# A change to a kernel

A Trainium2 kernel in Tile for eight cores. Each change is traced through the code before it is run; then its result is given, and at the end why.

## The inputs

From the reference program:

~~~python
kernel_name = 'mk_adj_preln_d2_adj_r2_1492f6'
_drawn_inputs = setup_float32
def setup_float32(seed: int=0):
    np.random.seed(seed)
    _w = jnp.asarray
    def _rec_inputs():
        import jax
        import jax.numpy as jnp
        _gk = jax.random.key(0)
        x = -0.0005207 + 1.001 * jax.random.normal(jax.random.fold_in(_gk, 1), (8192, 128), jnp.float32)
        _a = jax.random.bernoulli(jax.random.fold_in(_gk, 2), 0.000244141, (8192, 8192))
        _a = jnp.logical_or(_a, jnp.swapaxes(_a, -1, -2))
        _a = jnp.logical_or(_a, jnp.eye(8192, dtype=bool))
        _af = _a.astype(jnp.float32)
        adj = _af
        return (x, adj)
    x, adj = _rec_inputs()
    def _L0_gnn_setup():
        import jax, jax.numpy as jnp
        import numpy as np
        NEG_INF = -9000000000000000.0
        ALPHA = 0.2
        key = jax.random.key(0)
        ks = jax.random.split(key, 8)
        N, F = (4096, 128)
        h = jax.random.normal(ks[0], (N, F), dtype=jnp.float32)
        adj = jax.random.randint(ks[1], (N, N), 0, 2).astype(jnp.float32)
        W = jax.random.normal(ks[2], (F, F), dtype=jnp.float32) * 0.05
        a = jax.random.normal(ks[3], (2 * F, 1), dtype=jnp.float32) * 0.05
        w_ih = jax.random.normal(ks[4], (3 * F, F), dtype=jnp.float32) * 0.05
        w_hh = jax.random.normal(ks[5], (3 * F, F), dtype=jnp.float32) * 0.05
        b_ih = jax.random.normal(ks[6], (3 * F,), dtype=jnp.float32) * 0.05
        b_hh = jax.random.normal(ks[7], (3 * F,), dtype=jnp.float32) * 0.05
        return {'h': h, 'adj': adj, 'W': W, 'a': a, 'w_ih': w_ih, 'w_hh': w_hh, 'b_ih': b_ih, 'b_hh': b_hh}
    _L0_gnn_all = _L0_gnn_setup()
    _L0_gnn_in = {k: v for k, v in _L0_gnn_all.items() if k in ('W', 'a', 'w_ih', 'w_hh', 'b_ih', 'b_hh')}
    del _L0_gnn_all
    def _L1_gnn_setup():
        import jax, jax.numpy as jnp
        import numpy as np
        N_NODES = 8192
        D_FEAT = 128
        key = jax.random.key(0)
        k1, k2, k3 = jax.random.split(key, 3)
        x = jax.random.normal(k1, (N_NODES, D_FEAT), dtype=jnp.float32)
        adj_matrix = jax.random.uniform(k2, (N_NODES, N_NODES), dtype=jnp.float32) / N_NODES
        W = jax.random.normal(k3, (D_FEAT, D_FEAT), dtype=jnp.float32) / np.sqrt(D_FEAT)
        b = jnp.zeros((D_FEAT,), dtype=jnp.float32)
        return {'x': x, 'adj_matrix': adj_matrix, 'W': W, 'b': b}
    _L1_gnn_all = _L1_gnn_setup()
    _L1_gnn_in = {k: v for k, v in _L1_gnn_all.items() if k in ('W', 'b')}
    del _L1_gnn_all
    return {'x': x, 'adj': adj, 'L0_gnn_W': _L0_gnn_in['W'], 'L0_gnn_a': _L0_gnn_in['a'], 'L0_gnn_w_ih': _L0_gnn_in['w_ih'], 'L0_gnn_w_hh': _L0_gnn_in['w_hh'], 'L0_gnn_b_ih': _L0_gnn_in['b_ih'], 'L0_gnn_b_hh': _L0_gnn_in['b_hh'], 'L1_gnn_W': _L1_gnn_in['W'], 'L1_gnn_b': _L1_gnn_in['b']}
def setup_float32(seed=0):
    import zlib
    import numpy as np
    out = dict(_drawn_inputs(seed))
    spreads = {'L1_gnn_b': (0.0, 0.1)}
    factors = {'L0_gnn_a': 8.0, 'L0_gnn_b_hh': 4.693}
    for name, (base, spread) in spreads.items():
        noise = np.random.default_rng([zlib.crc32(name.encode()), seed]).standard_normal(out[name].shape)
        drawn = base * np.exp(spread * noise) if base else spread * noise
        out[name] = jnp.asarray(drawn.astype(out[name].dtype))
    for name, factor in factors.items():
        out[name] = (out[name] * factor).astype(out[name].dtype)
    return out
def setup_inputs():
    return {k: jnp.asarray(v).astype(jnp.bfloat16) for k, v in setup_float32(0).items()}
~~~

## The kernel

This version passes the check below.

~~~python
from concourse import mybir
import concourse.bass as bass
NC_ALL = ("core_a", "core_b", "hbm")
GROUPS = [list(range(8))]
A = mybir.AluOpType
F = mybir.ActivationFunctionType
BF = mybir.dt.bfloat16
F32 = mybir.dt.float32
I32 = mybir.dt.int32
ET = mybir.EngineType
AG = "R p f -> S p R f"
PW = 132
LIM = 36.0
LEAD = 8
def input_shard_spec():
    return {"x": (NC_ALL, None), "adj": (NC_ALL, None)}
def kernel(tc, ins, outs):
    with tc.manual_schedule(engines={ET.PE, ET.Activation, ET.DVE, ET.Pool, ET.SP}):
        body(tc, ins, outs)
def body(tc, ins, outs):
    nc = tc.nc
    out = outs[0]
    V, S, P, G = nc.vector, nc.scalar, nc.tensor, nc.gpsimd
    adj = ins["adj"].rearrange("(h p t) c -> h p t c", h=2, p=128, t=4)
    with tc.sbuf_pool(name="cst", bufs=1) as cst, \
            tc.sbuf_pool(name="stg", bufs=3) as stg, \
            tc.sbuf_pool(name="wrk", bufs=1) as wrk, \
            tc.sbuf_pool(name="xp", bufs=4) as xp, \
            tc.sbuf_pool(name="mp", bufs=2) as mp, \
            tc.sbuf_pool(name="tp", bufs=1) as tpool, \
            tc.psum_pool(name="pt", bufs=2) as ppt, \
            tc.psum_pool(name="pa", bufs=1) as ppa, \
            tc.psum_pool(name="pm", bufs=2) as ppm:
        def misc(name):
            return ppm.tile([128, 512], F32, name=name, tag="misc")
        order = [(hj, R) for hj in range(2) for R in range(8)]
        chs, pTs, Ts, Xs = {}, {}, {}, {}
        def load(n):
            if n >= 32:
                return
            h, (hj, R) = n // 16, order[n % 16]
            ch = stg.tile([128, 4, 512], BF, name="ch")
            chs[n] = ch
            c0 = R * 1024 + hj * 512
            nc.sync.dma_start(out=ch[:], in_=adj[h][:, :, c0:c0 + 512])
        def trans(n):
            pT = ppt.tile([128, 4, 512], BF, name="pT")
            pTs[n] = pT
            for tj in range(4):
                for t in range(4):
                    P.transpose(pT[:, tj, t * 128:(t + 1) * 128], chs[n][:, t, tj:tj + 509:4], ident[:])
        def evac(n, eng="act"):
            T = tpool.tile([128, 4, 512], BF, name=f"T{n}", tag=f"T{n}")
            Ts[n // 16, order[n % 16]] = T
            if eng == "act":
                S.activation(T[:], pTs[n][:], F.Copy)
            else:
                V.tensor_scalar(out=T[:].rearrange("p a b -> p (a b)").bitcast(I32), in0=pTs[n][:].rearrange("p a b -> p (a b)").bitcast(I32),
                                scalar1=0, scalar2=None, op0=A.bitwise_or)
        def front(n):
            if n < 32:
                trans(n)
                evac(n)
                load(n + 3)
        Ms = {}
        WHOLE = (15, 31)
        def mask(n):
            T = Ts[n // 16, order[n % 16]]
            M = tpool.tile([128, 4, 512], BF, name=f"M{n}", tag=f"T{24 + n}") if n < 6 else mp.tile([128, 4, 512], BF, name="M")
            V.tensor_scalar(out=M[:], in0=T[:], scalar1=0.0, scalar2=None, op0=A.is_gt)
            Ms[n] = M
        def weigh(n):
            h, (hj, R) = n // 16, order[n % 16]
            X = xp.tile([128, 4, 512], BF, name="X")
            Xs[n] = X
            if n not in Ms:
                mask(n)
            M = Ms[n]
            for tj in (2, 3, 0, 1):
                c = R * 4 + tj
                V.tensor_scalar(out=X[:, tj, :], in0=rho[:, h, :], scalar1=rall[:, hj, c:c + 1], scalar2=1.0, op0=A.mult, op1=A.max)
                if tj == 3 and n not in WHOLE:
                    G.tensor_tensor(out=X[:, 2:4, :], in0=X[:, 2:4, :], in1=M[:, 2:4, :], op=A.mult)
            w = 4 if n in WHOLE else 2
            V.tensor_tensor(out=X[:, 0:w, :], in0=X[:, 0:w, :], in1=M[:, 0:w, :], op=A.mult)
        accs = {}
        def mm(n, tjs):
            if not 0 <= n < 32:
                return
            h, (hj, R) = n // 16, order[n % 16]
            for tj in tjs:
                for t in range(4):
                    P.matmul(accs[h][:, t // 2, (t % 2) * PW:(t % 2) * PW + 129],
                             lhsT=Xs[n][:, tj, t * 128:(t + 1) * 128],
                             rhs=whv[:, hj, R, tj, 0:129],
                             start=(n % 16 == 0 and tj == 0 and t % 2 == 0), stop=(n % 16 == 15 and tj == 3),
                             skip_group_check=True)
        xt = cst.tile([128, 2, 4, 128], BF, name="xt")
        xv = ins["x"].rearrange("(h p t) d -> h p t d", h=2, p=128, t=4)
        nc.sync.dma_start(out=xt[:, 0], in_=xv[0])
        wnat0 = cst.tile([128, 128], BF, name="wnat0")
        wnat = tpool.tile([128, 8, 128], BF, name="wnat", tag="T30")
        nc.scalar.dma_start(out=wnat0[:], in_=ins["L0_gnn_W"][:, :])
        avec = cst.tile([128, 2], BF, name="avec")
        nc.scalar.dma_start(out=avec[:], in_=ins["L0_gnn_a"].rearrange("(k f) o -> f (k o)", k=2))
        nc.sync.dma_start(out=xt[:, 1], in_=xv[1])
        for n in range(3):
            load(n)
        idf = cst.tile([128, 128], F32, name="idf")
        V.memset(idf[:], 0.0)
        G.affine_select(out=idf[:], in_=idf[:], pattern=[[-1, 128]], compare_op=A.not_equal, fill=1.0, base=0, channel_multiplier=1)
        nhalf = cst.tile([128, 8], F32, name="nhalf")
        V.memset(nhalf[:], -0.5)
        ones2 = cst.tile([2, 128], BF, name="ones2")
        V.memset(ones2[:], 1.0)
        bias = cst.tile([2, 512], BF, name="bias")
        V.memset(bias[:], 0.0)
        pays = [cst.tile([128, 4, PW], BF, name=f"pay{hj}") for hj in range(2)]
        for p in pays:
            V.memset(p[:, :, 129], 0.0)
        ident = cst.tile([128, 128], BF, name="ident")
        V.tensor_copy(ident[:], idf[:])
        b1row = cst.tile([1, 128], BF, name="b1row")
        wh = cst.tile([128, 2, 8, 4 * PW], BF, name="wh")
        whv = wh[:].rearrange("p h r (k f) -> p h r k f", f=PW)
        def stats(src, ntile, pre):
            st = wrk.tile([128, ntile, 6], F32, name=pre + "st")
            for k in range(ntile):
                V.bn_stats(out=st[:, k, :], in_=src(k))
            return stats_b(st, ntile, pre)
        def stats_a(h):
            st = wrk.tile([128, 4, 6], F32, name=f"a{h}st")
            for k in range(4):
                V.bn_stats(out=st[:, k, :], in_=xt[:, h, k, :])
            return st, 4, f"a{h}"
        def stats_b(st, ntile, pre):
            mv = wrk.tile([128, ntile, 2], F32, name=pre + "mv")
            rs = wrk.tile([128, ntile], F32, name=pre + "rs")
            for k in range(ntile):
                V.bn_aggr(out=mv[:, k, :], in_=st[:, k, :])
            V.tensor_scalar(out=rs[:], in0=mv[:, :, 1], scalar1=1e-5, scalar2=None, op0=A.add)
            G.tensor_tensor(out=rs[:], in0=rs[:], in1=nhalf[:, 0:ntile], op=A.pow)
            return mv, rs
        xf = xt[:].rearrange("p h t d -> p (h t) d")
        hn = cst.tile([128, 8, 128], BF, name="hn")
        hT = cst.tile([128, 8, 128], BF, name="hT")
        wT = cst.tile([128, 8, 128], BF, name="wT")
        wmat = cst.tile([128, 130], BF, name="wmat")
        wsb = cst.tile([128, 128], BF, name="wsb")
        rho = cst.tile([128, 2, 512], BF, name="rho")
        rall = cst.tile([128, 2, 32], F32, name="rall")
        dl = cst.tile([128, 2, 4], F32, name="dl")
        def norm(h, mv, rs):
            for t in range(4):
                V.tensor_scalar(out=hn[:, 4 * h + t, :], in0=xf[:, 4 * h + t, :], scalar1=mv[:, t, 0:1], scalar2=rs[:, t:t + 1], op0=A.subtract, op1=A.mult)
        def flip(h):
            px = misc("px")
            pv = px[:, 0:256].bitcast(BF).rearrange("p (k i) -> p k i", k=4)
            for t in range(4):
                P.transpose(pv[:, t, :], hn[:, 4 * h + t, :], ident[:])
            V.tensor_scalar(out=hT[:, 4 * h:4 * h + 4, :], in0=pv, scalar1=0.0, scalar2=None, op0=A.max)
        def project(hj):
            pay = pays[hj]
            pwh = ppa.tile([128, 2, 512], F32, name="pwh", tag="acc")
            for t in range(4):
                P.matmul(pwh[:, t // 2, (t % 2) * 130:(t % 2) * 130 + 130], lhsT=hT[:, 4 * hj + t, :], rhs=wmat[:], start=t % 2 == 0, stop=True, skip_group_check=True)
            v = pwh[:, :, 0:260].rearrange("p b (k f) -> p b k f", f=130)
            pv = pay[:].rearrange("p (b k) f -> p b k f", b=2)
            dv = dl[:, hj, :].rearrange("p (b k) -> p b k", b=2)
            V.tensor_scalar(out=dv, in0=v[:, :, :, 129], scalar1=-LIM, scalar2=LIM, op0=A.max, op1=A.min)
            S.activation(dv, dv, F.Exp, scale=0.2)
            V.tensor_copy(pv[:, :, :, 130], v[:, :, :, 129])
            V.tensor_tensor(out=pv[:, :, :, 131], in0=v[:, :, :, 129], in1=pv[:, :, :, 130], op=A.subtract)
            V.tensor_copy(pay[:, :, 128], dl[:, hj, :])
            for b in range(2):
                V.tensor_tensor(out=pv[:, b, :, 0:128], in0=v[:, b, :, 0:128], in1=dv[:, b, :].unsqueeze(2).to_broadcast([128, 2, 128]), op=A.mult)
        def rows(h):
            pr = misc("pr")
            P.matmul(pr[:], lhsT=wsb[:], rhs=hT[:, 4 * h:4 * h + 4, :], start=True, stop=True)
            S.activation(rho[:, h, :], pr[:], F.Exp, scale=0.8)
            V.tensor_scalar(out=rho[:, h, :], in0=rho[:, h, :], scalar1=3.2e12, scalar2=None, op0=A.min)
        def cols(hj):
            whc = wh[:, hj].rearrange("p r (k f) -> p (r k) f", f=PW)
            V.tensor_tensor(out=rall[:, hj, :], in0=whc[:, :, 130], in1=whc[:, :, 131], op=A.add)
            V.tensor_scalar(out=rall[:, hj, :], in0=rall[:, hj, :], scalar1=-LIM, scalar2=LIM, op0=A.max, op1=A.min)
            S.activation(rall[:, hj, :], rall[:, hj, :], F.Exp, scale=0.8)
        pw = misc("pw")
        pwv = pw[:].bitcast(BF).rearrange("p (k i) -> p k i", k=8)
        P.transpose(pwv[:, 0, :], wnat0[:], ident[:])
        S.copy(wT[:, 0, :], pwv[:, 0, :])
        stt0 = stats_a(0)
        mv0, rs0 = stats_b(*stt0)
        V.tensor_copy(wmat[:, 0:128], wnat0[:])
        pwa = misc("pwa")
        P.matmul(pwa[:, 0:2], lhsT=wT[:, 0, :], rhs=avec[:], start=True, stop=True)
        S.copy(wmat[:, 128:130], pwa[:, 0:2])
        S.copy(wsb[:], pwa[:, 0:1].to_broadcast([128, 128]))
        stt1 = stats_a(1)
        norm(0, mv0, rs0)
        mv1, rs1 = stats_b(*stt1)
        flip(0)
        trans(0)
        evac(0)
        load(3)
        project(0)
        norm(1, mv1, rs1)
        flip(1)
        with tc.collective(replica_groups=GROUPS, shared_outs=[wh[:, 0], wh[:, 1]], sems=2) as cc:
            for hj in range(2):
                if hj == 1:
                    project(1)
                inc = cc.remote_dma_broadcast_einops(wh[:, hj], pays[hj][:].rearrange("p k f -> p (k f)"), remote_sem=cc.sems[hj], repeat=AG)
                cc.wait_inc(cc.sems[hj], inc, acquire=[wh[:, hj]])
        rows(0)
        for n in (1, 2):
            trans(n)
            evac(n)
            load(n + 3)
        mask(0)
        trans(3)
        evac(3, "dve")
        load(6)
        mask(1)
        V.tensor_scalar(out=hn[:], in0=hn[:], scalar1=0.0, scalar2=None, op0=A.max)
        trans(4)
        evac(4)
        load(7)
        mask(2)
        trans(5)
        evac(5, "dve")
        load(8)
        cols(0)
        rows(1)
        for n in (3, 5, 4):
            mask(n)
        front(6)
        front(7)
        b_ih = ins["L0_gnn_b_ih"].rearrange("(o n) -> o n", o=1)
        b_hh = ins["L0_gnn_b_hh"].rearrange("(o n) -> o n", o=1)
        w1T = wT[:, 1, :]
        wihT = wT[:, 2:5, :].rearrange("p g e -> p (g e)")
        whhT = wT[:, 5:8, :].rearrange("p g e -> p (g e)")
        b1b = cst.tile([128, 128], F32, name="b1b")
        def late_loads():
            nc.sync.dma_start(out=wnat[:, 1, :], in_=ins["L1_gnn_W"][:, :])
            nc.sync.dma_start(out=wnat[:, 2:5, :], in_=ins["L0_gnn_w_ih"].rearrange("(g e) f -> e g f", g=3))
            nc.sync.dma_start(out=wnat[:, 5:8, :], in_=ins["L0_gnn_w_hh"].rearrange("(g e) f -> e g f", g=3))
            nc.sync.dma_start(out=bias[0:1, 0:384], in_=b_ih)
            nc.sync.dma_start(out=bias[1:2, 0:256], in_=b_hh[:, 0:256])
            nc.sync.dma_start(out=bias[1:2, 384:512], in_=b_hh[:, 256:384])
            nc.sync.dma_start(out=b1row[:], in_=ins["L1_gnn_b"].rearrange("(o n) -> o n", o=1))
        def late_weights():
            pw = misc("pw2")
            pwv = pw[:].bitcast(BF).rearrange("p (k i) -> p k i", k=8)
            for k in range(1, 8):
                P.transpose(pwv[:, k, :], wnat[:, k, :], ident[:])
            S.copy(wT[:, 1:8, :], pwv[:, 1:8, :])
            pb1 = misc("pb1")
            P.matmul(pb1[:, 0:128], lhsT=ones2[0:1, :], rhs=b1row[:], start=True, stop=True)
            S.copy(b1b[:], pb1[:, 0:128])
        h2all = {}
        st8 = {}
        def t_norm(h):
            acc = accs[h]
            rden = wrk.tile([128, 2, 2], F32, name="rden")
            hp = wrk.tile([128, 4, 128], BF, name="hp")
            for b in range(2):
                av = acc[:, b, 0:2 * PW].rearrange("p (t f) -> p t f", f=PW)
                V.reciprocal(rden[:, b, :], av[:, :, 128])
                V.tensor_tensor(out=hp[:, 2 * b:2 * b + 2, :], in0=av[:, :, 0:128], in1=rden[:, b, :].unsqueeze(2).to_broadcast([128, 2, 128]), op=A.mult)
            st8["hp"] = hp
            st8["hpT"] = wrk.tile([128, 4, 128], BF, name="hpT")
            st8["gT"] = wrk.tile([128, 4, 128], BF, name="gT")
            for b in range(2):
                st8["rz", b] = wrk.tile([128, 2, 256], BF, name=f"rz{b}")
                st8["q", b] = wrk.tile([128, 2, 128], F32, name=f"q{b}")
                st8["n", b] = wrk.tile([128, 2, 128], BF, name=f"n{b}")
                st8["g", b] = wrk.tile([128, 2, 128], BF, name=f"g{b}")
                st8["h2", b] = wrk.tile([128, 2, 128], BF, name=f"h2_{b}")
        def t_hpT(h, b):
            if ("php", h) not in st8:
                php = misc("php")
                st8["php", h] = php[:, 0:256].bitcast(BF).rearrange("p (k i) -> p k i", k=4)
            phv = st8["php", h]
            for t in (2 * b, 2 * b + 1):
                P.transpose(phv[:, t, :], st8["hp"][:, t, :], ident[:])
            S.copy(st8["hpT"][:, 2 * b:2 * b + 2, :], phv[:, 2 * b:2 * b + 2, :])
        def t_gates_pre(h, o, k):
            P.matmul(o, lhsT=ones2[:], rhs=bias[:], start=True, stop=False, skip_group_check=True)
            P.matmul(o[:, 0:256], lhsT=hT[:, 4 * h + k, :], rhs=whhT[:, 0:256], start=False, stop=False, skip_group_check=True)
            P.matmul(o[:, 384:512], lhsT=hT[:, 4 * h + k, :], rhs=whhT[:, 256:384], start=False, stop=False, skip_group_check=True)
        def t_gates(o, k):
            P.matmul(o[:, 0:384], lhsT=st8["hpT"][:, k, :], rhs=wihT, start=False, stop=True, skip_group_check=True)
        def t_sig(pg, b, sl):
            S.activation(st8["rz", b][:, sl, :], pg[:, :, 0:256], F.Sigmoid)
        def t_q(pg, b, sl):
            q = st8["q", b]
            V.tensor_tensor(out=q[:, sl, :], in0=st8["rz", b][:, sl, 0:128], in1=pg[:, :, 384:512], op=A.mult)
            V.tensor_tensor(out=q[:, sl, :], in0=q[:, sl, :], in1=pg[:, :, 256:384], op=A.add)
        def t_tanh(b):
            S.activation(st8["n", b][:], st8["q", b][:], F.Tanh)
        def t_w(h, b):
            k0 = 4 * h + 2 * b
            e, xs = st8["g", b], xf[:, k0:k0 + 2, :]
            V.tensor_tensor(out=e[:], in0=st8["rz", b][:, :, 128:256], in1=hn[:, k0:k0 + 2, :], op=A.mult)
            V.tensor_tensor(out=xs, in0=xs, in1=e[:], op=A.add)
        def t_x1(h, b):
            k0 = 4 * h + 2 * b
            e, xs = st8["g", b], xf[:, k0:k0 + 2, :]
            V.scalar_tensor_tensor(out=e[:], in0=st8["rz", b][:, :, 128:256], scalar=1.0, in1=st8["n", b][:], op0=A.subtract, op1=A.mult)
            V.tensor_tensor(out=xs, in0=xs, in1=e[:], op=A.subtract)
            mv, st8["rs", b] = stats(lambda i: xs[:, i, :], 2, f"b{b}")
            for i in range(2):
                V.tensor_scalar(out=e[:, i, :], in0=xs[:, i, :], scalar1=mv[:, i, 0:1], scalar2=None, op0=A.subtract)
        def t_gT(h, b):
            if ("pgt", h) not in st8:
                pgt = misc("pgt")
                st8["pgt", h] = pgt[:, 0:256].bitcast(BF).rearrange("p (k i) -> p k i", k=4)
            pgv = st8["pgt", h]
            for i in range(2):
                P.transpose(pgv[:, 2 * b + i, :], st8["g", b][:, i, :], ident[:])
            S.activation(st8["gT"][:, 2 * b:2 * b + 2, :], pgv[:, 2 * b:2 * b + 2, :], F.Relu)
        def t_h2(h, b, cc):
            ph2 = misc("ph2")
            h2 = st8["h2", b]
            for i in range(2):
                P.matmul(ph2[:, i * 128:(i + 1) * 128], lhsT=st8["gT"][:, 2 * b + i, :], rhs=w1T, start=True, stop=True)
            for i in range(2):
                V.scalar_tensor_tensor(out=h2[:, i, :], in0=ph2[:, i * 128:(i + 1) * 128], scalar=st8["rs", b][:, i:i + 1], in1=b1b[:], op0=A.mult, op1=A.add)
            inc = cc.remote_dma_broadcast_einops(h2all[h, b][:], h2[:].rearrange("p t f -> p (t f)"), remote_sem=cc.sems[b], repeat=AG)
            cc.wait_inc(cc.sems[b], inc, acquire=[h2all[h, b][:]])
        def spread_tail():
            one = slice(0, 1), slice(1, 2)
            t_hpT(0, 0)
            t_hpT(0, 1)
            yield
            pg = {}
            for b in range(2):
                for i in range(2):
                    pg[i] = misc("pg")[:].rearrange("p (o f) -> p o f", o=1)
                    t_gates_pre(0, pg[i][:, 0, :], 2 * b + i)
                    t_gates(pg[i][:, 0, :], 2 * b + i)
                    t_sig(pg[i], b, one[i])
                if b == 1:
                    t_x1(0, 0)
                yield
                for i in range(2):
                    t_q(pg[i], b, one[i])
                t_tanh(b)
                t_w(0, b)
                yield
            t_gT(0, 0)
            t_x1(0, 1)
            yield
            for b in range(2):
                h2all[0, b] = stg.tile([128, 8, 256], BF, name=f"ha0{b}", tag="ch")
            with tc.collective(replica_groups=GROUPS, shared_outs=[h2all[0, 0][:], h2all[0, 1][:]], sems=2) as cc:
                t_h2(0, 0, cc)
                t_gT(0, 1)
                yield
                t_h2(0, 1, cc)
            yield
        def last_tail():
            both = slice(0, 2)
            pg = {0: ppt.tile([128, 2, 512], F32, name="pg0", tag="pT")}
            for i in range(2):
                t_gates_pre(1, pg[0][:, i, :], i)
            t_norm(1)
            pg[1] = ppa.tile([128, 2, 512], F32, name="pg1", tag="acc")
            some_l1(2)
            for b in range(2):
                t_hpT(1, b)
            some_l1(1)
            for i in range(2):
                t_gates(pg[0][:, i, :], i)
            t_sig(pg[0], 0, both)
            for i in range(2):
                t_gates_pre(1, pg[1][:, i, :], 2 + i)
                t_gates(pg[1][:, i, :], 2 + i)
            t_sig(pg[1], 1, both)
            some_l1(8)
            for b in range(2):
                t_q(pg[b], b, both)
                t_tanh(b)
                t_w(1, b)
            t_x1(1, 0)
            t_gT(1, 0)
            with tc.collective(replica_groups=GROUPS, shared_outs=[h2all[1, 0][:], h2all[1, 1][:]], sems=2) as cc:
                some_l1(2)
                t_h2(1, 0, cc)
                t_x1(1, 1)
                some_l1(1)
                t_gT(1, 1)
                some_l1(1)
                t_h2(1, 1, cc)
        L1 = {}
        def l1(p, ih, R, ts=(0, 1, 2, 3)):
            hj, b = p
            for i in range(2):
                for t in ts:
                    P.matmul(L1["acc"][:, ih, t * 128:(t + 1) * 128],
                             lhsT=Ts[ih, (hj, R)][:, 2 * b + i, t * 128:(t + 1) * 128],
                             rhs=h2all[hj, b][:, R, i * 128:(i + 1) * 128],
                             start=(p == (0, 0) and R == 0 and i == 0 and t == 0),
                             stop=(p == (1, 1) and R == 7 and i == 1),
                             skip_group_check=True)
        early = [((0, b), ih, R) for b in range(2) for R in range(8) for ih in range(2)]
        def some_l1(k):
            for _ in range(k):
                if early:
                    l1(*early.pop(0))
        tail0 = None
        for n in range(32):
            if n == 0:
                accs[0] = ppa.tile([128, 2, 512], F32, name="acc0", tag="acc")
            if n == 2:
                cols(1)
                late_loads()
            if n == 10:
                late_weights()
            if tail0 is not None:
                next(tail0, None)
            front(n + LEAD)
            if n < 32:
                weigh(n)
            if n == 16:
                mm(14, (2, 3))
                mm(15, (0, 1, 2, 3))
                t_norm(0)
                tail0 = spread_tail()
                accs[1] = ppa.tile([128, 2, 512], F32, name="acc1", tag="acc")
            elif n == 17:
                mm(16, (0, 1))
            else:
                mm(n - 2, (2, 3))
                mm(n - 1, (0, 1))
            if n == 24:
                L1["acc"] = ppt.tile([128, 2, 512], F32, name="l1acc", tag="pT")
            if n >= 27:
                some_l1(2)
        mm(30, (2, 3))
        mm(31, (0, 1, 2, 3))
        for b in range(2):
            h2all[1, b] = xp.tile([128, 8, 256], BF, name=f"ha1{b}", tag="X")
        last_tail()
        some_l1(99)
        every = cst.tile([128, 4, 8, 256], BF, name="every", tag="wh")
        ov = out.rearrange("(r h p u t) f -> h u p r (t f)", r=8, h=2, p=128, u=2, t=2)
        obs = [cst.tile([128, 512], BF, name=f"ob{ih}", tag=f"pay{ih}") for ih in range(2)]
        for R in range(8):
            for ih in range(2):
                l1((1, 0), ih, R)
        with tc.collective(replica_groups=GROUPS, shared_outs=[every[:, k] for k in range(4)], sems=4) as cc:
            for ih in range(2):
                for u in range(2):
                    k = 2 * ih + u
                    for R in range(8):
                        l1((1, 1), ih, R, (2 * u, 2 * u + 1))
                    ob = obs[ih][:, 256 * u:256 * u + 256]
                    k0 = 4 * ih + 2 * u
                    V.tensor_tensor(out=ob, in0=L1["acc"][:, ih, 256 * u:256 * u + 256], in1=xf[:, k0:k0 + 2, :].rearrange("p k f -> p (k f)"), op=A.add)
                    inc = cc.remote_dma_broadcast_einops(every[:, k], ob, remote_sem=cc.sems[k], repeat=AG)
                    cc.wait_inc(cc.sems[k], inc, acquire=[every[:, k]])
        for k in range(4):
            nc.sync.dma_start(out=ov[k // 2, k % 2], in_=every[:, k])
~~~

## The check

Each version is built for the chip and then run in the instruction-level simulator with its race detector on. The run must end, and the outputs must be finite and agree with the reference within bounds. A version can fail by a data race, a semaphore race, a deadlock, NaN or inf, wrong values, a read of memory that it has not written, or a refusal by the build. The simulator fills memory that was never written with NaN and refuses most reads of bytes that still belong to an earlier tile. Tile gives a tile its slot at its first write; tiles of one tag take their slots in the order in which the code first writes them, while other ready work may be reordered; a deadlock over slots is found when the kernel is built.

## Change 1, to the kernel above

~~~diff
--- before.py
+++ after.py
@@ -11,7 +11,7 @@
 AG = "R p f -> S p R f"
 PW = 132
 LIM = 36.0
-LEAD = 8
+LEAD = 4
 def input_shard_spec():
     return {"x": (NC_ALL, None), "adj": (NC_ALL, None)}
 def kernel(tc, ins, outs):
@@ -43,10 +43,11 @@
             chs[n] = ch
             c0 = R * 1024 + hj * 512
             nc.sync.dma_start(out=ch[:], in_=adj[h][:, :, c0:c0 + 512])
-        def trans(n):
-            pT = ppt.tile([128, 4, 512], BF, name="pT")
-            pTs[n] = pT
-            for tj in range(4):
+        def trans(n, tjs=(0, 1, 2, 3)):
+            if n not in pTs:
+                pTs[n] = ppt.tile([128, 4, 512], BF, name="pT")
+            pT = pTs[n]
+            for tj in tjs:
                 for t in range(4):
                     P.transpose(pT[:, tj, t * 128:(t + 1) * 128], chs[n][:, t, tj:tj + 509:4], ident[:])
         def evac(n, eng="act"):
@@ -81,6 +82,8 @@
                 V.tensor_scalar(out=X[:, tj, :], in0=rho[:, h, :], scalar1=rall[:, hj, c:c + 1], scalar2=1.0, op0=A.mult, op1=A.max)
                 if tj == 3 and n not in WHOLE:
                     G.tensor_tensor(out=X[:, 2:4, :], in0=X[:, 2:4, :], in1=M[:, 2:4, :], op=A.mult)
+            if n + 1 < 32 and n + 1 not in Ms:
+                mask(n + 1)
             w = 4 if n in WHOLE else 2
             V.tensor_tensor(out=X[:, 0:w, :], in0=X[:, 0:w, :], in1=M[:, 0:w, :], op=A.mult)
         accs = {}
@@ -150,20 +153,27 @@
         rho = cst.tile([128, 2, 512], BF, name="rho")
         rall = cst.tile([128, 2, 32], F32, name="rall")
         dl = cst.tile([128, 2, 4], F32, name="dl")
-        def norm(h, mv, rs):
-            for t in range(4):
+        def norm(h, mv, rs, ts=(0, 1, 2, 3)):
+            for t in ts:
                 V.tensor_scalar(out=hn[:, 4 * h + t, :], in0=xf[:, 4 * h + t, :], scalar1=mv[:, t, 0:1], scalar2=rs[:, t:t + 1], op0=A.subtract, op1=A.mult)
         def flip(h):
+            flip_pe(h)
+            flip_dve(h)
+        pxs = {}
+        def flip_dve(h):
+            V.tensor_scalar(out=hT[:, 4 * h:4 * h + 4, :], in0=pxs[h], scalar1=0.0, scalar2=None, op0=A.max)
+        def flip_pe(h):
             px = misc("px")
             pv = px[:, 0:256].bitcast(BF).rearrange("p (k i) -> p k i", k=4)
             for t in range(4):
                 P.transpose(pv[:, t, :], hn[:, 4 * h + t, :], ident[:])
-            V.tensor_scalar(out=hT[:, 4 * h:4 * h + 4, :], in0=pv, scalar1=0.0, scalar2=None, op0=A.max)
-        def project(hj):
+            pxs[h] = pv
+        def project(hj, mid=lambda: None):
             pay = pays[hj]
             pwh = ppa.tile([128, 2, 512], F32, name="pwh", tag="acc")
             for t in range(4):
                 P.matmul(pwh[:, t // 2, (t % 2) * 130:(t % 2) * 130 + 130], lhsT=hT[:, 4 * hj + t, :], rhs=wmat[:], start=t % 2 == 0, stop=True, skip_group_check=True)
+            mid()
             v = pwh[:, :, 0:260].rearrange("p b (k f) -> p b k f", f=130)
             pv = pay[:].rearrange("p (b k) f -> p b k f", b=2)
             dv = dl[:, hj, :].rearrange("p (b k) -> p b k", b=2)
@@ -197,14 +207,17 @@
         S.copy(wsb[:], pwa[:, 0:1].to_broadcast([128, 128]))
         stt1 = stats_a(1)
         norm(0, mv0, rs0)
+        flip_pe(0)
+        trans(0, (0, 1))
         mv1, rs1 = stats_b(*stt1)
-        flip(0)
-        trans(0)
+        flip_dve(0)
+        project(0, lambda: norm(1, mv1, rs1, (0, 1)))
+        trans(0, (2, 3))
+        norm(1, mv1, rs1, (2, 3))
         evac(0)
         load(3)
-        project(0)
-        norm(1, mv1, rs1)
         flip(1)
+        trans(1, (0, 1))
         with tc.collective(replica_groups=GROUPS, shared_outs=[wh[:, 0], wh[:, 1]], sems=2) as cc:
             for hj in range(2):
                 if hj == 1:
@@ -212,29 +225,17 @@
                 inc = cc.remote_dma_broadcast_einops(wh[:, hj], pays[hj][:].rearrange("p k f -> p (k f)"), remote_sem=cc.sems[hj], repeat=AG)
                 cc.wait_inc(cc.sems[hj], inc, acquire=[wh[:, hj]])
         rows(0)
-        for n in (1, 2):
-            trans(n)
-            evac(n)
-            load(n + 3)
         mask(0)
-        trans(3)
-        evac(3, "dve")
-        load(6)
+        trans(1, (2, 3))
+        evac(1)
+        load(4)
+        trans(2)
+        evac(2, "dve")
+        load(5)
         mask(1)
+        cols(0)
         V.tensor_scalar(out=hn[:], in0=hn[:], scalar1=0.0, scalar2=None, op0=A.max)
-        trans(4)
-        evac(4)
-        load(7)
-        mask(2)
-        trans(5)
-        evac(5, "dve")
-        load(8)
-        cols(0)
-        rows(1)
-        for n in (3, 5, 4):
-            mask(n)
-        front(6)
-        front(7)
+        front(3)
         b_ih = ins["L0_gnn_b_ih"].rearrange("(o n) -> o n", o=1)
         b_hh = ins["L0_gnn_b_hh"].rearrange("(o n) -> o n", o=1)
         w1T = wT[:, 1, :]
@@ -320,8 +321,9 @@
             for i in range(2):
                 P.transpose(pgv[:, 2 * b + i, :], st8["g", b][:, i, :], ident[:])
             S.activation(st8["gT"][:, 2 * b:2 * b + 2, :], pgv[:, 2 * b:2 * b + 2, :], F.Relu)
-        def t_h2(h, b, cc):
-            ph2 = misc("ph2")
+        def t_h2(h, b, cc, ph2=None):
+            if ph2 is None:
+                ph2 = misc("ph2")
             h2 = st8["h2", b]
             for i in range(2):
                 P.matmul(ph2[:, i * 128:(i + 1) * 128], lhsT=st8["gT"][:, 2 * b + i, :], rhs=w1T, start=True, stop=True)
@@ -360,39 +362,46 @@
                 yield
                 t_h2(0, 1, cc)
             yield
-        def last_tail():
-            both = slice(0, 2)
-            pg = {0: ppt.tile([128, 2, 512], F32, name="pg0", tag="pT")}
+        def last_pre(pg):
+            pg[0] = ppt.tile([128, 2, 512], F32, name="pg0", tag="pT")
+            pg[1] = [misc("pg1") for _ in range(2)]
             for i in range(2):
                 t_gates_pre(1, pg[0][:, i, :], i)
+            for i in range(2):
+                t_gates_pre(1, pg[1][i][:], 2 + i)
+        def last_tail(pg):
             t_norm(1)
-            pg[1] = ppa.tile([128, 2, 512], F32, name="pg1", tag="acc")
-            some_l1(2)
-            for b in range(2):
-                t_hpT(1, b)
+            scr = ppa.tile([128, 2, 512], F32, name="scr", tag="acc")
+            st8["php", 1] = scr[:, 0, 0:256].bitcast(BF).rearrange("p (k i) -> p k i", k=4)
+            st8["pgt", 1] = scr[:, 0, 256:512].bitcast(BF).rearrange("p (k i) -> p k i", k=4)
             some_l1(1)
+            t_hpT(1, 0)
+            t_hpT(1, 1)
+            some_l1(1)
             for i in range(2):
                 t_gates(pg[0][:, i, :], i)
-            t_sig(pg[0], 0, both)
-            for i in range(2):
-                t_gates_pre(1, pg[1][:, i, :], 2 + i)
-                t_gates(pg[1][:, i, :], 2 + i)
-            t_sig(pg[1], 1, both)
-            some_l1(8)
-            for b in range(2):
-                t_q(pg[b], b, both)
-                t_tanh(b)
-                t_w(1, b)
+            t_sig(pg[0], 0, slice(0, 2))
+            for i in range(2):
+                t_gates(pg[1][i][:], 2 + i)
+                t_sig(pg[1][i][:].rearrange("p (o f) -> p o f", o=1), 1, slice(i, i + 1))
+            some_l1(6)
+            t_q(pg[0], 0, slice(0, 2))
+            t_tanh(0)
+            for i in range(2):
+                t_q(pg[1][i][:].rearrange("p (o f) -> p o f", o=1), 1, slice(i, i + 1))
+            t_tanh(1)
+            t_w(1, 0)
             t_x1(1, 0)
             t_gT(1, 0)
+            t_w(1, 1)
+            t_x1(1, 1)
             with tc.collective(replica_groups=GROUPS, shared_outs=[h2all[1, 0][:], h2all[1, 1][:]], sems=2) as cc:
-                some_l1(2)
-                t_h2(1, 0, cc)
-                t_x1(1, 1)
+                some_l1(1)
+                t_h2(1, 0, cc, scr[:, 1, 0:256])
                 some_l1(1)
                 t_gT(1, 1)
                 some_l1(1)
-                t_h2(1, 1, cc)
+                t_h2(1, 1, cc, scr[:, 1, 256:512])
         L1 = {}
         def l1(p, ih, R, ts=(0, 1, 2, 3)):
             hj, b = p
@@ -434,15 +443,17 @@
             else:
                 mm(n - 2, (2, 3))
                 mm(n - 1, (0, 1))
-            if n == 24:
+            if n == 28:
                 L1["acc"] = ppt.tile([128, 2, 512], F32, name="l1acc", tag="pT")
-            if n >= 27:
+            if n >= 28:
                 some_l1(2)
         mm(30, (2, 3))
+        pg = {}
+        last_pre(pg)
         mm(31, (0, 1, 2, 3))
         for b in range(2):
             h2all[1, b] = xp.tile([128, 8, 256], BF, name=f"ha1{b}", tag="X")
-        last_tail()
+        last_tail(pg)
         some_l1(99)
         every = cst.tile([128, 4, 8, 256], BF, name="every", tag="wh")
         ov = out.rearrange("(r h p u t) f -> h u p r (t f)", r=8, h=2, p=128, u=2, t=2)
~~~

### Trace

1. The diff, in order.
 - `LEAD` goes from 8 to 4.
 - `trans` takes `tjs` and reuses `pTs[n]` (pool `pt`, two slots of two banks).
 - `weigh(n)` calls `mask(n + 1)` before the last DVE multiply (tags T24..T29 below 6, then pool `mp`, two slots).
 - `norm` takes `ts`. `flip` splits into `flip_pe` and `flip_dve`, sharing `pxs`. `project` takes a callback `mid`.
 - The prologue is reordered: `trans(0)` and `trans(1)` are halved.
 - After `rows(0)`, the block running up to `front(7)` is replaced by a shorter one ending in `front(3)`.
 - `t_h2` takes an optional `ph2`. `last_pre` is new. `last_tail` uses `scr` (tag `acc`) and two `misc` tiles.
 - `l1acc` is first written at n = 28 instead of 24, and `last_pre` runs before `mm(31)`.

2. Does `LEAD = 4` keep the fronts complete? The prologue handles 0, 1, 2 and `front(3)`. The loop issues `front(4)` at n=0, `front(20)` at n=16 and `front(31)` at n=27. Loads: 0..2 at the start, 3, 4, 5 in the prologue, 6 in `front(3)`, then n+3 each, ending with 31 in `front(28)` at n=24. Every chunk is loaded and transposed once. `mask(n+1)` at n reads T[n+1], evacuated at least three iterations earlier in code order. This closes.

3. Do the mask slots cycle? M0 and M1 come from the prologue, M2 from `weigh(1)`, M5 from `weigh(4)`, M6 from `weigh(5)` into `mp`. M8, written in `weigh(7)`, needs the slot of M6, whose DVE and GpSimd readers were all issued in `weigh(6)`. Neither reader needs anything later. T24 first receives adjacency at `front(24)`, n=20, long after M0's use at n=0. T30 holds `wnat` until `late_weights` at n=10, and `T[30]` arrives at n=26. These close.

4. Do the stage slots still work, now that loads run later than `h2all[0, b]`? `spread_tail` is created at n=16 and first advanced at n=17. The yields put `t_h2(0, 0, cc)` at n=23 and `t_h2(0, 1, cc)` at n=24. Before `front(27)` at n=23, chunks 27, 28 and 29 occupy the three slots of tag `ch`. The first `h2all` tile needs chunk 27 freed by `trans(27)`, later in PE's order, but PE reaches it without the broadcast: `t_gT(0, 1)` and `mm(21)`, `mm(22)` rest on earlier work. The second `h2all` tile takes the slot of 28, load 30 that of 29, and load 31 the slot of chunk 30, freed by `trans(30)` at n=26, before `trans(31)` at n=27. This holds if the pool hands out whichever slot is freed. A fixed rotation would instead make load 31 wait for `h2all[0, 0]`, read by `some_l1` only from n=28 on, behind `trans(31)`. The allocator is described as drawing from a free pool, so this stays a lesser risk and is not followed further.

5. PSUM slots: pT0 opens with `trans(0, (0, 1))`, its other half follows `project(0)`, and pT1 opens before the collective. pT2 needs `evac(0)`, already issued. At the end, `l1acc` at n=28 takes the slot of pT30 and `pg0` that of pT31, both evacuated by n=27. The `misc` tag has two slots, and `last_pre` takes both. `php` and `pgt` for h=1 are preset in `st8`, and both `ph2` operands are slices of `scr`, so no third `misc` request occurs while they are live. `scr` waits for `acc1`, whose last readers are in `t_norm(1)`. This closes.

6. Do the packed regions of `scr` disturb accumulation? Bank 0 holds two transposed halves, which never accumulate. Bank 1 holds the two `ph2` halves, each a single `start=True` matmul. The Trainium skill's PSUM page says `first_mm` clears bits and not data, so earlier columns survive. Accesses by two different engines to one bank of one tile are serialized by the framework. Gates in `pg[1][i]` each have their own bank, started by the full-width bias matmul. Closed.

7. Prologue operands: `project(0, lambda: norm(1, mv1, rs1, (0, 1)))` runs after `stats_b(*stt1)`, so the statistics exist. The remaining `norm(1, ..., (2, 3))` precedes `flip(1)`. `hT[:, 4:8]` is written by `flip(1)` before `project(1)`. The in-place relu of `hn` comes after both flips. Closed.

8. The removed block also carried non-mask calls. It contained `cols(0)` and `rows(1)`. The replacement is `rows(0)`, `mask(0)`, `trans`, `evac`, `load`, `mask(1)`, `cols(0)`, the `hn` clamp and `front(3)`. Where is `rows(1)` now? The loop's `n == 2` branch still has only `cols(1)` and `late_loads()`. `n == 10` has `late_weights()`. `n == 16` has `t_norm(0)` and the tail. No added line in any hunk calls `rows`. The hunk offsets agree with the printed unchanged lines, so no other edit is hidden.

9. Who else writes `rho[:, 1, :]`? The writers of `rho` are both inside `rows(h)`: the `S.activation(rho[:, h, :], ...)` and the in-place `V.tensor_scalar(... scalar1=3.2e12 ...)`. `rho` is one tile `[128, 2, 512]` in the `cst` pool, with no memset. With only `rows(0)` called, bytes 0..1023 of each partition are written and bytes 1024..2047 never are.

10. Who reads it? `weigh(n)` uses `in0=rho[:, h, :]` with h = n // 16. n=0 and n=15 give h=0, written. n=16 gives h=1, and the first DVE instruction, tj=2, reads all 512 unwritten columns; n=17..31 do the same. The simulator fills such bytes with NaN, so any NaN passing the max with 1.0 would flow through `mm` into `accs[1]`. The primary event is the read of never-written memory, on every schedule and every core.

11. Weighing: the slot order in step 4 is only possible trouble, and the other rearrangements close. The lost `rows(1)` is certain. The forecast is failure at `weigh(16)`, reading the half of `rho` that nothing fills; a NaN report is the nearest alternative wording of the same fault, and a build-time slot deadlock the next.

Verdict before the run: it reads memory that it has not written, or goes out of bounds (chance of passing: 3 in 100).

### Result

The version read memory that it had not written, or went out of bounds.

~~~text
concourse.bass_interp.WorkerFailure: Worker process crashed during simulation: 1 (exit code 1), 2 (exit code 1), 3 (exit code 1), 4 (exit code 1), 5 (exit code 1), 6 (exit code 1), 7 (exit code 1), 8 (exit code 1)
Worker 1 raised RuntimeError: Attempt to read data for sbuf tensor rho_161 (id: 27) accessed memory that's uninitialized
(The other workers' errors are in this exception's `raised`, and on stderr.)
~~~

## Trying a fix

Steps 8 to 10 found this fault: `rho_161 (id: 27)` in Worker 1's error is the tile `rho`, whose half `rho[:, 1, :]` lost its writers with `rows(1)` and is read from `weigh(16)` on. The call belongs back after `cols(0)`, where `hT[:, 4:8, :]` is ready.

~~~diff
--- before.py
+++ after.py
@@ -235,4 +235,5 @@
         mask(1)
         cols(0)
+        rows(1)
         V.tensor_scalar(out=hn[:], in0=hn[:], scalar1=0.0, scalar2=None, op0=A.max)
         front(3)
~~~

`rows(1)` writes all 512 columns of the second half of `rho` before the loop. Its `pr` is the second of two `misc` slots and is released by the `Exp` activation, so no slot wait closes a cycle, and no SBUF is added. The build accepted the slot order and the bytes are otherwise unchanged. What remains is the part after `weigh(16)`, which never ran: the late stage slots, `scr` and `last_pre` traced clean, so a hidden race there is the main risk. Chance of passing: 88 in 100.

The patched version passed the check.

The run confirms that `rows(1)` was all that the check lacked; it tried this one place only, and the patched version was not run on a chip. The try's words that the late stage slots "traced clean" are too strong: step 4 had left one risk open there. The patch cures the fault: the second half of `rho` gets its real values. This work again stands in the prologue, as before the change. Beside `cols(1)` at `n == 2` would also precede every reader.

## Why change 1 failed

The deciding rule is the stated check's: the simulator refuses most reads of memory that was never written, the DVE read of `rho[:, 1, :]` in `weigh(16)` among them. Before the change, the removed block issued `rows(1)` after its `cols(0)`, ahead of the whole loop, and that call alone protected `weigh(16)` and later. By the code a chip would be harmed too: leftover SBUF bytes would act as the row factors of the whole h = 1 half, giving wrong results (not run).

The trace in hindsight. The forecast was right, by the true cause. Step 8 decided it, and steps 9 and 10 hold on recount.

Step 1 is false in one clause: "`l1acc` is first written at n = 28 instead of 24" takes the `tile()` call for the first write. Before the change the call stood at n = 24 and the first write, by `some_l1(2)`, at n = 27. Step 6 is false in one count: each `ph2` half of `scr` takes two `start=True` matmuls of 128 columns, one for each `i`, not a single one; its conclusion stands, because the second clears bits and not data.

Step 2's "at least three iterations earlier" fails at n = 1 and n = 2, where T[2] and T[3] come from the prologue; the evacuation still comes first. Step 4 names `mm(22)` among the work ahead of `trans(27)`, but the `mm(21, (2, 3))` and `mm(22, (0, 1))` of n = 23 follow `front(27)`; the calls just ahead of its tail step are `mm(20, (2, 3))` and `mm(21, (0, 1))` of n = 22, which do not need the broadcast either.

None of these slips bears on the forecast. Step 4's doubt, left on the free-pool description, is settled for the build and simulator: the patched version keeps the same loads and `h2all` tiles, and passes. It does not have the deadlock that step 4 raised as possible.

To carry over. When a change removes a block of interleaved prologue calls, list every call in it and find where each is issued now; for one that is gone, check whether it was the only writer of a slice that a later loop trip reads.
